# A change to a kernel

A Trainium2 kernel in Tile for eight cores. Each change is traced through the code before it is run; then its result is given, and at the end why.

## The inputs

From the reference program:

~~~python
kernel_name = 'mk_prb_d1_jaxref_r4_b4c94a'
~~~

The reference program's inputs, by name, type and shape, before any split over the cores:

~~~text
L0_attn_x: bfloat16 [4, 2048, 256]
L0_attn_Wq: bfloat16 [256, 256]
L0_attn_bq: bfloat16 [256]
L0_attn_Wk: bfloat16 [256, 256]
L0_attn_bk: bfloat16 [256]
L0_attn_Wv: bfloat16 [256, 256]
L0_attn_bv: bfloat16 [256]
L0_attn_Wp: bfloat16 [256, 256]
L0_attn_bp: bfloat16 [256]
L0_attn_bias_table: bfloat16 [499, 16]
L0_attn_temperature: bfloat16 [1]
L0_ffn_w1: bfloat16 [1024, 256]
L0_ffn_b1: bfloat16 [1024]
L0_ffn_w2: bfloat16 [256, 1024]
L0_ffn_b2: bfloat16 [256]
~~~

## The kernel

This version passes the check below.

~~~python
import numpy as np
import ml_dtypes
import concourse.bass as bass
import concourse.tile as tile
from concourse import mybir
from contextlib import ExitStack
FP = mybir.dt.float32
BF = mybir.dt.bfloat16
ALU = mybir.AluOpType
ACTF = mybir.ActivationFunctionType
AX = mybir.AxisListType
ET = mybir.EngineType
NTOK = 2048
EMB = 256
NH = 16
NHG = 4
NT = 16
WLEN = 768
SLOTS = 3
QB = [(0, 512), (512, 256), (768, 128), (896, 128)]
KORD = [0, 1, 2, 3, 4, 5, 8, 9, 10, 11, 12, 13, 6, 7, 14, 15]
BIAS = {(6, 0): 1, (7, 0): 0, (7, 1): 1, (14, 0): 3, (15, 0): 2, (15, 1): 3}
def input_shard_spec():
    return {"L0_attn_x": (("core_a", "core_b"), None, None)}
def kernel(tc, ins, outs):
    nc = tc.nc
    out = outs[0]
    pid = nc.partition_id()
    half = pid % 2
    ident_np = np.eye(128, dtype=np.float32).astype(ml_dtypes.bfloat16)
    ident_d = nc.inline_tensor(ident_np, name="ident_c")
    flip_d = nc.inline_tensor(np.ascontiguousarray(ident_np[::-1]), name="flip_c")
    scr = nc.dram_tensor("bias_scr", [NH, WLEN], BF)
    scr2 = nc.dram_tensor("bias_scr2", [NH, 512], BF)
    with ExitStack() as st:
        con = st.enter_context(tc.sbuf_pool(name="con", bufs=1))
        wk = st.enter_context(tc.sbuf_pool(name="wk", bufs=2))
        pp = st.enter_context(tc.sbuf_pool(name="pp", bufs=5))
        w1p = st.enter_context(tc.sbuf_pool(name="w1p", bufs=1))
        dr = st.enter_context(tc.tile_pool(name="dr", bufs=1, space=bass.MemoryType.DRAM))
        ps_s = st.enter_context(tc.psum_pool(name="ps_s", bufs=2))
        ps_a = st.enter_context(tc.psum_pool(name="ps_a", bufs=1))
        ps_m = st.enter_context(tc.psum_pool(name="ps_m", bufs=1))
        st.enter_context(tc.manual_schedule(engines={ET.Activation, ET.PE, ET.DVE, ET.Pool}))
        nc.scalar.preload_act_table_set("natural_log_exp_and_others")
        xo = con.tile([128, NT, EMB], BF, name="xo")
        xv = ins["L0_attn_x"][0].rearrange("(i two p) c -> two p i c", two=2, p=128)
        own = xv[bass.ds(half, 1)].rearrange("o p i c -> (o p) i c")
        oth = xv[bass.ds(1 - half, 1)].rearrange("o p i c -> (o p) i c")
        nc.sync.dma_start(out=xo[:, 0:2], in_=own[:, 0:2])
        nc.sync.dma_start(out=xo[:, 2:4], in_=own[:, 2:4])
        wraw = {}
        def load_w(nm, eng):
            t = con.tile([128, 2, EMB], BF, name="raw" + nm)
            eng.dma_start(out=t[:], in_=ins["L0_attn_" + nm].rearrange("(k p) c -> p k c", p=128))
            wraw[nm] = t
        load_w("Wk", nc.scalar)
        load_w("Wq", nc.scalar)
        ident = con.tile([128, 128], BF, name="ident")
        nc.scalar.dma_start(out=ident[:], in_=ident_d[:, :])
        brow = con.tile([1, 3, NH, 32], BF, name="brow")
        nc.gpsimd.memset(brow[:], 0.0)
        nc.gpsimd.memset(brow[:, 1, :, 16:17], 1.0)
        tmp1 = con.tile([128, 1], BF, name="tmp1")
        with nc.allow_non_contiguous_dma(reason="padded bias rows"):
            nc.scalar.dma_start(out=tmp1[:], in_=ins["L0_attn_temperature"][:].partition_broadcast(128))
            for k, nm in enumerate(("bq", "bk", "bv")):
                nc.sync.dma_start(out=brow[:, k, :, 0:16], in_=ins["L0_attn_" + nm].rearrange("(o h d) -> o h d", o=1, d=16))
            nc.sync.dma_start(out=xo[:, 4:8], in_=own[:, 4:8])
            load_w("Wv", nc.sync)
        nc.sync.dma_start(out=xo[:, 8:12], in_=oth[:, 0:4])
        tab = con.tile([128, 4, NH], BF, name="tab")
        tv = ins["L0_attn_bias_table"]
        nc.sync.dma_start(out=xo[:, 12:16], in_=oth[:, 4:8])
        flip = con.tile([128, 128], BF, name="flip")
        wpad = {}
        for nm in ("Wk", "Wq"):
            t = con.tile([128, 2, NH, 32], BF, name="pad" + nm)
            nc.gpsimd.memset(t[:], 0.0)
            wpad[nm] = t
        epsb = con.tile([128, 1], FP, name="epsb")
        nc.vector.memset(epsb[:], 1e-5)
        one1 = con.tile([1, 1], BF, name="one1")
        nc.vector.memset(one1[:], 1.0)
        ones = con.tile([128, 128], BF, name="ones")
        nc.vector.memset(ones[:], 1.0 / 1024.0)
        wz = con.tile([128, 512], BF, name="wz")
        nc.vector.memset(wz[:], 0.0)
        vt = con.tile([128, NT, NH, 32], BF, name="vt")
        nc.gpsimd.memset(vt[:, 0:4, :, 16:32], 1.0)
        wp_pad = con.tile([128, NHG, EMB], BF, name="wp_pad")
        w1n = con.tile([128, 8, EMB], BF, name="w1n")
        w2n = con.tile([128, 2, 1024], BF, name="w2n")
        bpb = con.tile([128, EMB], BF, name="bpb")
        b2b = con.tile([128, EMB], BF, name="b2b")
        b1b = con.tile([128, 8], BF, name="b1b")
        sc = con.tile([128, 1], FP, name="sc")
        bqk = con.tile([128, 3, NHG], FP, name="bqk")
        bqs = con.tile([128, NHG], FP, name="bqs")
        bv_b = con.tile([128, NHG], BF, name="bv_b")
        def later_loads():
            nc.sync.dma_start(out=tab[:, 0:3, :], in_=tv[0:384, :].rearrange("(k p) h -> p k h", p=128))
            nc.sync.dma_start(out=tab[0:115, 3, :], in_=tv[384:499, :])
            nc.sync.dma_start(out=flip[:], in_=flip_d[:, :])
            nc.sync.dma_start(out=w1n[:], in_=ins["L0_ffn_w1"].rearrange("(t p) c -> p t c", p=128))
            nc.sync.dma_start(out=w2n[:], in_=ins["L0_ffn_w2"].rearrange("(t p) c -> p t c", p=128))
            wpv = ins["L0_attn_Wp"].rearrange("(g j d) c -> j d g c", j=4, d=16)
            for j in range(4):
                nc.sync.dma_start(out=wp_pad[32 * j:32 * j + 16, :, :], in_=wpv[j])
            nc.sync.dma_start(out=bpb[:], in_=ins["L0_attn_bp"][:].partition_broadcast(128))
            nc.sync.dma_start(out=b2b[:], in_=ins["L0_ffn_b2"][:].partition_broadcast(128))
            with nc.allow_non_contiguous_dma(reason="tiny"):
                nc.sync.dma_start(out=b1b[:], in_=ins["L0_ffn_b1"].rearrange("(t p) -> p t", p=128))
        mv = con.tile([128, NT, 2], FP, name="mv")
        rstd = con.tile([128, NT], FP, name="rstd")
        xnT = con.tile([128, 2, NTOK], BF, name="xnT")
        kT = con.tile([128, NHG, NTOK], BF, name="kT")
        qT = con.tile([128, NHG, 1024], BF, name="qT")
        xns = {}
        def stats(i0, n):
            bs = [wk.tile([128, 6], FP, name="bs%d" % k) for k in range(n)]
            for k in range(n):
                nc.vector.bn_stats(bs[k][:], xo[:, i0 + k, :])
                if k:
                    nc.vector.bn_aggr(mv[:, i0 + k - 1, :], bs[k - 1][:])
            nc.vector.bn_aggr(mv[:, i0 + n - 1, :], bs[n - 1][:])
        def ln_rstd(i0, n):
            s = slice(i0, i0 + n)
            nc.scalar.activation(rstd[:, s], mv[:, s, 1], ACTF.Ln, bias=epsb[:])
            nc.scalar.activation(rstd[:, s], rstd[:, s], ACTF.Exp, scale=-0.5)
        def ln_apply(c, zs, eng):
            if c not in xns:
                xns[c] = wk.tile([128, 4, EMB], BF, name="xn")
            for z in zs:
                i = 4 * c + z
                eng.tensor_scalar(xns[c][:, z, :], xo[:, i, :], mv[:, i, 0:1], rstd[:, i:i + 1], op0=ALU.subtract, op1=ALU.mult)
        def transp(c, pool, nm, split=False):
            pt = pool.tile([128, 2, 512], BF, name=nm)
            for z in range(4):
                for k in range(2):
                    nc.tensor.transpose(pt[:, k, 128 * z:128 * z + 128], xns[c][:, z, 128 * k:128 * k + 128], ident[:])
                if split:
                    warm_up(1, 256)
            cs = slice(512 * c, 512 * c + 512)
            if split:
                nc.vector.tensor_copy(xnT[:, 0, cs], pt[:, 0, :])
                nc.scalar.copy(xnT[:, 1, cs], pt[:, 1, :])
            else:
                nc.vector.tensor_copy(xnT[:, :, cs], pt[:])
        def proj_mm(p, nm, g, cs):
            for k in range(2):
                nc.tensor.matmul(p, wpad[nm][:, k, 4 * g:4 * g + 4, :].rearrange("p h d -> p (h d)"), xnT[:, k, cs], start=(k == 0), stop=(k == 1))
        def proj_k(g, a, w):
            p = ps_m.tile([128, w], FP, name="M")
            proj_mm(p[:], "Wk", g, slice(a, a + w))
            nc.vector.tensor_scalar_add(kT[:, g, a:a + w], p[:], bqk[:, 1, g:g + 1])
        def proj_q(g, a, w):
            p = ps_m.tile([128, w], FP, name="M")
            proj_mm(p[:], "Wq", g, slice(a, a + w))
            nc.vector.tensor_scalar(qT[:, g, a:a + w], p[:], bqk[:, 0, g:g + 1], sc[:], op0=ALU.add, op1=ALU.mult)
        def proj_v(i):
            p = ps_m.tile([128, 2, EMB], FP, name="M")
            for z in range(2):
                for k in range(2):
                    nc.tensor.matmul(p[:, z, :], xnT[:, k, 128 * (i + z):128 * (i + z) + 128], wraw["Wv"][:, k, :], start=(k == 0), stop=(k == 1))
            nc.vector.tensor_copy(vt[:, i:i + 2, :, 0:16], p[:].rearrange("p z (h d) -> p z h d", d=16))
        biasT = con.tile([128, 4, NH, 128], BF, name="biasT")
        wext = con.tile([NH, WLEN], FP, name="wext")
        whl = con.tile([NH, WLEN], BF, name="whl")
        t498 = con.tile([NH, 1], FP, name="t498")
        def bias_prep():
            pb = ps_m.tile([NH, 512], BF, name="M")
            for k in range(4):
                nc.tensor.transpose(pb[:, 128 * k:128 * k + 128], tab[:, k, :], ident[:])
            nc.vector.tensor_copy(t498[:], pb[:, 498:499])
            nc.vector.tensor_scalar(whl[:, 0:499], pb[:, 0:499], t498[:], sc[0:NH, :], op0=ALU.subtract, op1=ALU.mult)
            nc.sync.dma_start(out=scr[:, :], in_=whl[:])
            nc.sync.dma_start(out=scr2[:, :], in_=whl[:, bass.ds(half * 256, 512)])
            sa, sb = scr[:, :], scr2[:, :]
            for blk in range(4):
                if blk < 2:
                    src = bass.AP(sa.tensor, 128 * (1 + 2 * blk), [[1, 128], [WLEN, NH], [1, 128]])
                else:
                    src = bass.AP(sb.tensor, 256 * (blk - 2), [[1, 128], [512, NH], [1, 128]])
                nc.sync.dma_start(out=biasT[:, blk], in_=src)
        alpha1 = con.tile([128, 8], FP, name="alpha1")
        b1 = con.tile([128, 8], FP, name="b1")
        w1T = con.tile([128, 2, 1024], BF, name="w1T")
        w2T = con.tile([128, 8, EMB], BF, name="w2T")
        al2 = con.tile([128, EMB], FP, name="al2")
        hT = con.tile([128, 8, 1024], BF, name="hT")
        base = con.tile([128, 8, EMB], FP, name="base")
        cb = con.tile([128, EMB], FP, name="cb")
        sg = w1p.tile([128, 8, EMB], BF, name="sg")
        sl = w1p.tile([128, 8, EMB], BF, name="sl")
        w2r = w1p.tile([128, 8, EMB], BF, name="w2r")
        bvr = con.tile([128, NHG, 128], BF, name="bvr")
        def f_alpha(z):
            nc.vector.tensor_reduce(alpha1[:, z:z + 1], w1n[:, z, :], axis=AX.X, op=ALU.add, apply_absolute_value=True)
            if z == 7:
                nc.vector.tensor_scalar_mul(alpha1[:], alpha1[:], 1.0 / EMB)
                nc.vector.tensor_copy(b1[:], b1b[:])
        def f_sign(dst, src, z):
            s = slice(2 * z, 2 * z + 2)
            nc.vector.tensor_scalar(sg[:, s, :], src[:, s, :], 0.0, None, op0=ALU.is_gt)
            nc.vector.tensor_scalar(sl[:, s, :], src[:, s, :], 0.0, None, op0=ALU.is_lt)
            nc.vector.tensor_sub(dst[:, s, :], sg[:, s, :], sl[:, s, :])
        def f_w1t(q):
            pt = ps_m.tile([128, 2, 256], BF, name="M")
            for k in range(2):
                for t in range(2):
                    nc.tensor.transpose(pt[:, k, 128 * t:128 * t + 128], sg[:, 2 * q + t, 128 * k:128 * k + 128], ident[:])
            nc.vector.tensor_copy(w1T[:, :, 256 * q:256 * q + 256], pt[:])
        def f_w2t(q):
            pt = ps_m.tile([128, 2, EMB], BF, name="M")
            for t in range(2):
                for d in range(2):
                    nc.tensor.transpose(pt[:, t, 128 * d:128 * d + 128], w2n[:, d, 128 * (2 * q + t):128 * (2 * q + t) + 128], ident[:])
            nc.vector.tensor_copy(w2r[:, 2 * q:2 * q + 2, :], pt[:])
        def f_abs(z):
            s = slice(2 * z, 2 * z + 2)
            nc.vector.tensor_mul(sg[:, s, :], w2T[:, s, :], w2r[:, s, :])
        part = {}
        down_done = set()
        def piece(key, n, z, shape, mm, done):
            if z == 0:
                part[key] = ps_m.tile(shape, FP, name="M")
            mm(part[key], z)
            if z == n - 1:
                done(part.pop(key))
        def f_al2(z):
            def mm(p, z):
                for t in (2 * z, 2 * z + 1):
                    nc.tensor.matmul(p[:], ones[:], sg[:, t, :], start=(t == 0), stop=(t == 7))
            piece("al2", 4, z, [128, EMB], mm, lambda p: nc.vector.tensor_copy(al2[:], p[:]))
        def f_cb():
            nc.vector.tensor_copy(bvr[:], bv_b[:].unsqueeze(2).to_broadcast([128, NHG, 128]))
            pc = ps_m.tile([128, EMB], FP, name="M")
            for g in range(NHG):
                nc.tensor.matmul(pc[:], bvr[:, g, :], wp_pad[:, g, :], start=(g == 0), stop=(g == NHG - 1))
            nc.vector.tensor_add(cb[:], pc[:], bpb[:])
            nc.vector.tensor_add(cb[:], cb[:], b2b[:])
            for i in range(8):
                nc.gpsimd.tensor_tensor(base[:, i, :], xo[:, i, :], cb[:], op=ALU.add)
        def f_up(t):
            p = ps_s.tile([128, 2, 512], FP, name="S")
            for c in range(2):
                for k in range(2):
                    nc.tensor.matmul(p[:, c, :], w1T[:, k, 128 * t:128 * t + 128], xnT[:, k, 512 * c:512 * c + 512], start=(k == 0), stop=(k == 1))
            nc.scalar.activation(hT[:, t, :].rearrange("p (c f) -> p c f", c=2), p[:], ACTF.Gelu, bias=b1[:, t:t + 1], scale=alpha1[:, t:t + 1])
        def f_down(i, z):
            def mm(p, z):
                for t in (2 * z, 2 * z + 1):
                    nc.tensor.matmul(p[:], hT[:, t, 128 * i:128 * i + 128], w2T[:, t, :], start=(t == 0), stop=(t == 7))
            def done(p):
                down_done.add(i)
                yb = wk.tile([128, EMB], FP, name="yb")
                nc.vector.tensor_mul(yb[:], p[:], al2[:])
                nc.gpsimd.tensor_tensor(base[:, i, :], base[:, i, :], yb[:], op=ALU.add)
            piece("down", 4, z, [128, EMB], mm, done)
        attT = con.tile([128, NHG, 1024], BF, name="attT")
        ob = con.tile([128, 8, EMB], BF, name="ob")
        mask = [16 + (i % 16) for i in range(32)]
        units = []
        for bi, (q0, qw) in enumerate(QB):
            m = 512 // qw
            for g in range(NHG):
                for kg in range(NT // m):
                    for j in range(4):
                        units.append((bi, g, kg, j))
        nb0 = NHG * NT * 4
        tiles = [units[i:min(i + SLOTS, nb0)] for i in range(0, nb0, SLOTS)]
        gelu_at = len(tiles)
        tiles += [units[i:i + SLOTS] for i in range(nb0, len(units), SLOTS)]
        state = {}
        fill = []
        ofill = []
        vfill = []
        def norm_piece(bi, g, accs, den, a, w):
            q0, qw = QB[bi]
            nc.vector.reciprocal(den[:, a:a + w], den[:, a:a + w])
            nc.vector.tensor_mul(attT[:, g, q0 + a:q0 + a + w], accs[:, a:a + w], den[:, a:a + w])
            if g == NHG - 1 and a + w == qw:
                for i in range(q0 // 128, (q0 + qw) // 128):
                    for z in range(2):
                        ofill.append(lambda i=i, z=z: out_tile(i, z))
                ofill.append(lambda: send_block(bi))
        def out_tile(i, z):
            assert i in down_done
            def mm(p, z):
                for g in (2 * z, 2 * z + 1):
                    nc.tensor.matmul(p[:], attT[:, g, 128 * i:128 * i + 128], wp_pad[:, g, :], start=(g == 0), stop=(g == NHG - 1))
            piece("out", 2, z, [128, EMB], mm, lambda p: nc.vector.tensor_add(ob[:, i, :], p[:], base[:, i, :]))
        def send_block(bi):
            q0, qw = QB[bi]
            i0, n = q0 // 128, qw // 128
            mine = ob[:, i0:i0 + n, :].rearrange("p i c -> p (i c)")
            every = dr.tile([128, 8, n * EMB], BF, name="every%d" % bi)
            with tc.collective(replica_groups=[list(range(8))], shared_outs=[every[:]], sems=1) as cc:
                (recv,) = cc.sems
                inc = cc.remote_dma_broadcast_einops(every[:], mine, remote_sem=recv, repeat="R p f -> S p R f")
                cc.wait_inc(recv, inc, acquire=[every[:]])
            ov = out.rearrange("b (i two p) c -> p b two i c", two=2, p=128)
            ev = every[:].rearrange("p (b two) (i c) -> p b two i c", two=2, c=EMB)
            for t in range(2):
                eng = nc.scalar if (bi == len(QB) - 1 and t) else nc.sync
                if n == 1:
                    eng.dma_start(out=ov[:, :, t, i0], in_=ev[:, :, t, 0])
                else:
                    for b in range(4):
                        eng.dma_start(out=ov[:, b, t, i0:i0 + n, :], in_=ev[:, b, t])
        def finish_head_group(bi, g):
            q0, qw = QB[bi]
            acc = state.pop((bi, g))
            accs = wk.tile([128, 512], FP, name="accs")
            den = wk.tile([128, 512], FP, name="den")
            nc.vector.tensor_copy(accs[:, 0:qw], acc[:, 0:qw])
            nc.vector.stream_shuffle(den[:, 0:qw], accs[:, 0:qw], mask)
            if bi == len(QB) - 1 and g == NHG - 1:
                for q in (vfill, ofill):
                    while q:
                        q.pop(0)()
                nc.scalar.activation(den[:, 0:qw], den[:, 0:qw], ACTF.Ln)
                nc.scalar.activation(den[:, 0:qw], den[:, 0:qw], ACTF.Exp, scale=-1.0)
                nc.vector.tensor_mul(attT[:, g, q0:q0 + qw], accs[:, 0:qw], den[:, 0:qw])
                for z in range(2):
                    out_tile(q0 // 128, z)
                send_block(bi)
                return
            for a in range(0, qw, 64):
                vfill.append(lambda a=a: norm_piece(bi, g, accs, den, a, 64))
        def emit_S(tu):
            S = ps_s.tile([128, SLOTS, 512], FP, name="S")
            for z in range(4):
                for s, (bi, g, kg, j) in enumerate(tu):
                    q0, qw = QB[bi]
                    m = 512 // qw
                    if z >= m:
                        continue
                    r = slice(32 * j, 32 * j + 32)
                    kt = KORD[kg * m + z]
                    nc.tensor.matmul(S[:, s, z * qw:(z + 1) * qw], kT[r, g, 128 * kt:128 * kt + 128], qT[r, g, q0:q0 + qw], start=True, stop=True, tile_position=(32 * j, 0))
            for s, (bi, g, kg, j) in enumerate(tu):
                q0, qw = QB[bi]
                m = 512 // qw
                for z in range(m):
                    kt = KORD[kg * m + z]
                    for il in range(2):
                        if (kt, il) in BIAS and q0 <= 128 * il < q0 + qw:
                            a = z * qw + 128 * il - q0
                            nc.tensor.matmul(S[:, s, a:a + 128], flip[:], biasT[:, BIAS[(kt, il)], 4 * g + j, :], start=False, stop=True, skip_group_check=True)
            return S
        def emit_exp(tu, S):
            P = pp.tile([128, SLOTS, 512], BF, name="P")
            n = len(tu)
            nc.scalar.activation(P[:, 0:n, :], S[:, 0:n, :], ACTF.Exp)
            return P
        def emit_AV(key, tu, P):
            bi, g = key
            q0, qw = QB[bi]
            m = 512 // qw
            if key not in state:
                state[key] = ps_a.tile([128, 512], FP, name="acc")
            acc = state[key]
            for z in range(m):
                for s, (ub, ug, kg, j) in enumerate(tu):
                    if (ub, ug) != key:
                        continue
                    n = kg * m + z
                    nc.tensor.matmul(acc[32 * j:32 * j + 32, 0:qw], vt[:, KORD[n], 4 * g + j, :], P[:, s, z * qw:(z + 1) * qw], start=(n == 0), stop=(n == NT - 1), tile_position=(0, 32 * j))
            if any(u[:2] == key and u[2] == NT // m - 1 and u[3] == 3 for u in tu):
                finish_head_group(bi, g)
                return True
            return False
        warm = ps_a.tile([128, 512], FP, name="acc")
        def warm_up(n, w=512):
            for _ in range(n):
                nc.tensor.matmul(warm[:, 0:w], ones[:], wz[:, 0:w], start=True, stop=True)
        warm_up(18)
        for nm in ("Wk", "Wq"):
            nc.scalar.copy(wpad[nm][:, :, :, 0:16], wraw[nm][:].rearrange("p k (h d) -> p k h d", d=16))
        stats(0, 4)
        ln_rstd(0, 4)
        nc.vector.tensor_scalar(sc[:], tmp1[:], 0.1, 10.0, op0=ALU.max, op1=ALU.min)
        nc.vector.reciprocal(sc[:], sc[:])
        nc.vector.tensor_scalar_mul(sc[:], sc[:], 1.0 / 16.0)
        pbias = ps_m.tile([128, 3, NHG], FP, name="M")
        for k in range(3):
            for g in range(NHG):
                nc.tensor.matmul(pbias[:, k, g:g + 1], brow[:, k, 4 * g:4 * g + 4, :].rearrange("o h d -> o (h d)"), one1[:], start=True, stop=True)
        ln_apply(0, range(4), nc.vector)
        nc.vector.tensor_copy(bqk[:], pbias[:])
        nc.vector.tensor_scalar_mul(bqs[:], bqk[:, 0, :], sc[:])
        transp(0, ps_s, "S", split=True)
        nc.vector.tensor_copy(bv_b[:], pbias[:, 2, :])
        pk = ps_s.tile([128, SLOTS, 512], FP, name="S")
        warm_up(2)
        proj_mm(pk[:, 1, :], "Wq", 0, slice(0, 512))
        proj_mm(pk[:, 0, :], "Wk", 0, slice(0, 512))
        stats(4, 4)
        ln_rstd(4, 4)
        nc.scalar.activation(qT[:, 0, 0:256], pk[:, 1, 0:256], ACTF.Identity, bias=bqs[:, 0:1], scale=sc[:])
        nc.vector.tensor_scalar(qT[:, 0, 256:512], pk[:, 1, 256:512], bqk[:, 0, 0:1], sc[:], op0=ALU.add, op1=ALU.mult)
        nc.scalar.activation(kT[:, 0, 0:128], pk[:, 0, 0:128], ACTF.Identity, bias=bqk[:, 1, 0:1])
        nc.vector.tensor_scalar_add(kT[:, 0, 128:512], pk[:, 0, 128:512], bqk[:, 1, 0:1])
        nc.gpsimd.memset(tab[:], 0.0)
        nc.gpsimd.memset(wp_pad[:], 0.0)
        later_loads()
        def dve_pool_apply(c, nd):
            ln_apply(c, range(nd), nc.vector)
            ln_apply(c, range(nd, 4), nc.gpsimd)
        def late_memsets():
            nc.gpsimd.memset(vt[:, 4:16, :, 16:32], 1.0)
            nc.gpsimd.memset(whl[:], 0.0)
        slot = {
            0: [lambda: None, lambda: dve_pool_apply(1, 1), lambda: proj_v(0), lambda: stats(8, 1)],
            1: [late_memsets, lambda: proj_v(2), lambda: stats(9, 3)],
            2: [lambda: ln_rstd(8, 4), lambda: dve_pool_apply(2, 1)],
            3: [lambda: transp(1, ps_m, "M"), lambda: stats(12, 1)],
            4: [lambda: proj_k(0, 512, 512), lambda: stats(13, 1)],
            5: [lambda: proj_v(4), lambda: stats(14, 2)],
            6: [lambda: transp(2, ps_m, "M"), bias_prep],
            7: [lambda: proj_k(0, 1024, 512), lambda: ln_rstd(12, 4), lambda: dve_pool_apply(3, 1)],
            8: [lambda: proj_v(8)], 9: [lambda: proj_v(10)],
            10: [lambda: transp(3, ps_m, "M")], 11: [lambda: proj_k(0, 1536, 512)],
            12: [lambda: proj_v(12)], 13: [lambda: proj_v(6)], 14: [lambda: proj_v(14)],
        }
        def kq(g):
            return [lambda c=c: proj_k(g, 256 * c, 256) for c in range(8)] + [lambda c=c: proj_q(g, 256 * c, 256) for c in range(2)]
        kq1 = kq(1)
        fill += kq1[8:] + kq1[:8]
        fill += [lambda q=q: f_w1t(q) for q in range(4)] + kq(2)
        fill += [lambda q=q: f_w2t(q) for q in range(4)] + kq(3)
        late = [lambda z=z: f_al2(z) for z in range(4)] + [f_cb]
        fill += [lambda g=g, c=c: proj_q(g, 256 * c, 256) for g in range(4) for c in (2, 3)]
        vfill += [lambda z=z: f_sign(sg, w1n, z) for z in range(4)]
        vlate = [lambda z=z: f_alpha(z) for z in range(8)]
        vlate2 = [lambda z=z: f_sign(w2T, w2r, z) for z in range(4)] + [lambda z=z: f_abs(z) for z in range(4)] + [lambda: fill.extend(late)]
        fill2 = [lambda i=i, z=z: f_down(i, z) for i in range(8) for z in range(4)]
        pend = []
        for t, tu in enumerate(tiles):
            if t == gelu_at:
                while pend:
                    emit_AV(*pend.pop(0)[1:])
                while fill or vfill:
                    for q in (vfill, fill):
                        if q:
                            q.pop(0)()
                for u in range(8):
                    f_up(u)
                fill += fill2
            S = emit_S(tu)
            for fn in slot.get(t, []):
                if fn is slot[t][0] and t in (0, 2):
                    fn()
            P = emit_exp(tu, S)
            if t == 30:
                vfill += vlate
            if t == 52:
                vfill += vlate2
            closing = any(p[0] <= t - 2 and p[1] != pend[0][1] for p in pend) if pend else False
            if t >= 12 and vfill and not closing:
                vfill.pop(0)()
            done = False
            while pend and pend[0][0] <= t - 2 and not (done and pend[0][1] not in state):
                done = emit_AV(*pend.pop(0)[1:]) or done
            for fn in slot.get(t, []):
                if not (fn is slot[t][0] and t in (0, 2)):
                    fn()
            if t >= 15:
                first = [fill, ofill] if (len(fill) > 16 or "down" in part) else [ofill, fill]
                for q in first:
                    if q:
                        q.pop(0)()
                        break
            for key in sorted(set(u[:2] for u in tu)):
                pend.append((t, key, tu, P))
        while pend:
            emit_AV(*pend.pop(0)[1:])
            while vfill:
                vfill.pop(0)()
            while ofill:
                ofill.pop(0)()
~~~

## The check

Each version is built for the chip and then run in the instruction-level simulator with its race detector on. The run must end, and the outputs must be finite and agree with the reference within bounds. A version can fail by a data race, a semaphore race, a deadlock, NaN or inf, wrong values, a read of memory that it has not written, or a refusal by the build. The simulator fills memory that was never written with NaN and refuses most reads of bytes that still belong to an earlier tile. Tile gives a tile its slot at its first write; tiles of one tag take their slots in the order in which the code first writes them, while other ready work may be reordered; a deadlock over slots is found when the kernel is built.

## Change 1, to the kernel above

~~~diff
--- before.py
+++ after.py
@@ -88,6 +88,7 @@
         nc.vector.memset(wz[:], 0.0)
         vt = con.tile([128, NT, NH, 32], BF, name="vt")
         nc.gpsimd.memset(vt[:, 0:4, :, 16:32], 1.0)
+        nc.gpsimd.memset(vt[:, 4:16, :, 16:32], 1.0)
         wp_pad = con.tile([128, NHG, EMB], BF, name="wp_pad")
         w1n = con.tile([128, 8, EMB], BF, name="w1n")
         w2n = con.tile([128, 2, 1024], BF, name="w2n")
@@ -98,6 +99,10 @@
         bqk = con.tile([128, 3, NHG], FP, name="bqk")
         bqs = con.tile([128, NHG], FP, name="bqs")
         bv_b = con.tile([128, NHG], BF, name="bv_b")
+        whl = con.tile([NH, WLEN], BF, name="whl")
+        nc.gpsimd.memset(wp_pad[:], 0.0)
+        nc.gpsimd.memset(tab[:], 0.0)
+        nc.gpsimd.memset(whl[:], 0.0)
         def later_loads():
             nc.sync.dma_start(out=tab[:, 0:3, :], in_=tv[0:384, :].rearrange("(k p) h -> p k h", p=128))
             nc.sync.dma_start(out=tab[0:115, 3, :], in_=tv[384:499, :])
@@ -134,19 +139,12 @@
             for z in zs:
                 i = 4 * c + z
                 eng.tensor_scalar(xns[c][:, z, :], xo[:, i, :], mv[:, i, 0:1], rstd[:, i:i + 1], op0=ALU.subtract, op1=ALU.mult)
-        def transp(c, pool, nm, split=False):
-            pt = pool.tile([128, 2, 512], BF, name=nm)
+        def transp(c):
+            pt = ps_m.tile([128, 2, 512], BF, name="M")
             for z in range(4):
                 for k in range(2):
                     nc.tensor.transpose(pt[:, k, 128 * z:128 * z + 128], xns[c][:, z, 128 * k:128 * k + 128], ident[:])
-                if split:
-                    warm_up(1, 256)
-            cs = slice(512 * c, 512 * c + 512)
-            if split:
-                nc.vector.tensor_copy(xnT[:, 0, cs], pt[:, 0, :])
-                nc.scalar.copy(xnT[:, 1, cs], pt[:, 1, :])
-            else:
-                nc.vector.tensor_copy(xnT[:, :, cs], pt[:])
+            nc.vector.tensor_copy(xnT[:, :, 512 * c:512 * c + 512], pt[:])
         def proj_mm(p, nm, g, cs):
             for k in range(2):
                 nc.tensor.matmul(p, wpad[nm][:, k, 4 * g:4 * g + 4, :].rearrange("p h d -> p (h d)"), xnT[:, k, cs], start=(k == 0), stop=(k == 1))
@@ -165,8 +163,6 @@
                     nc.tensor.matmul(p[:, z, :], xnT[:, k, 128 * (i + z):128 * (i + z) + 128], wraw["Wv"][:, k, :], start=(k == 0), stop=(k == 1))
             nc.vector.tensor_copy(vt[:, i:i + 2, :, 0:16], p[:].rearrange("p z (h d) -> p z h d", d=16))
         biasT = con.tile([128, 4, NH, 128], BF, name="biasT")
-        wext = con.tile([NH, WLEN], FP, name="wext")
-        whl = con.tile([NH, WLEN], BF, name="whl")
         t498 = con.tile([NH, 1], FP, name="t498")
         def bias_prep():
             pb = ps_m.tile([NH, 512], BF, name="M")
@@ -304,11 +300,8 @@
             ev = every[:].rearrange("p (b two) (i c) -> p b two i c", two=2, c=EMB)
             for t in range(2):
                 eng = nc.scalar if (bi == len(QB) - 1 and t) else nc.sync
-                if n == 1:
-                    eng.dma_start(out=ov[:, :, t, i0], in_=ev[:, :, t, 0])
-                else:
-                    for b in range(4):
-                        eng.dma_start(out=ov[:, b, t, i0:i0 + n, :], in_=ev[:, b, t])
+                for b in range(4):
+                    eng.dma_start(out=ov[:, b, t, i0:i0 + n, :], in_=ev[:, b, t])
         def finish_head_group(bi, g):
             q0, qw = QB[bi]
             acc = state.pop((bi, g))
@@ -372,11 +365,11 @@
                 finish_head_group(bi, g)
                 return True
             return False
-        warm = ps_a.tile([128, 512], FP, name="acc")
         def warm_up(n, w=512):
             for _ in range(n):
                 nc.tensor.matmul(warm[:, 0:w], ones[:], wz[:, 0:w], start=True, stop=True)
-        warm_up(18)
+        warm = ps_a.tile([128, 512], FP, name="acc")
+        warm_up(15)
         for nm in ("Wk", "Wq"):
             nc.scalar.copy(wpad[nm][:, :, :, 0:16], wraw[nm][:].rearrange("p k (h d) -> p k h d", d=16))
         stats(0, 4)
@@ -390,39 +383,43 @@
                 nc.tensor.matmul(pbias[:, k, g:g + 1], brow[:, k, 4 * g:4 * g + 4, :].rearrange("o h d -> o (h d)"), one1[:], start=True, stop=True)
         ln_apply(0, range(4), nc.vector)
         nc.vector.tensor_copy(bqk[:], pbias[:])
+        nc.vector.tensor_copy(bv_b[:], pbias[:, 2, :])
         nc.vector.tensor_scalar_mul(bqs[:], bqk[:, 0, :], sc[:])
-        transp(0, ps_s, "S", split=True)
-        nc.vector.tensor_copy(bv_b[:], pbias[:, 2, :])
-        pk = ps_s.tile([128, SLOTS, 512], FP, name="S")
+        pts = [ps_s.tile([128, 512], BF, name="S") for _ in range(2)]
+        for z in range(4):
+            for k in range(2):
+                nc.tensor.transpose(pts[k][:, 128 * z:128 * z + 128], xns[0][:, z, 128 * k:128 * k + 128], ident[:])
         warm_up(2)
-        proj_mm(pk[:, 1, :], "Wq", 0, slice(0, 512))
-        proj_mm(pk[:, 0, :], "Wk", 0, slice(0, 512))
-        stats(4, 4)
-        ln_rstd(4, 4)
-        nc.scalar.activation(qT[:, 0, 0:256], pk[:, 1, 0:256], ACTF.Identity, bias=bqs[:, 0:1], scale=sc[:])
-        nc.vector.tensor_scalar(qT[:, 0, 256:512], pk[:, 1, 256:512], bqk[:, 0, 0:1], sc[:], op0=ALU.add, op1=ALU.mult)
-        nc.scalar.activation(kT[:, 0, 0:128], pk[:, 0, 0:128], ACTF.Identity, bias=bqk[:, 1, 0:1])
-        nc.vector.tensor_scalar_add(kT[:, 0, 128:512], pk[:, 0, 128:512], bqk[:, 1, 0:1])
-        nc.gpsimd.memset(tab[:], 0.0)
-        nc.gpsimd.memset(wp_pad[:], 0.0)
+        nc.scalar.copy(xnT[:, 1, 0:512], pts[1][:])
+        nc.vector.tensor_copy(xnT[:, 0, 0:512], pts[0][:])
+        pq = [ps_s.tile([128, 256], FP, name="S") for _ in range(2)]
+        pk = ps_m.tile([128, 512], FP, name="M")
+        for k in range(2):
+            for z in range(2):
+                nc.tensor.matmul(pq[z][:], wpad["Wq"][:, k, 0:4, :].rearrange("p h d -> p (h d)"), xnT[:, k, 256 * z:256 * z + 256], start=(k == 0), stop=(k == 1))
+        proj_mm(pk[:], "Wk", 0, slice(0, 512))
+        warm_up(3)
+        stats(4, 2)
+        nc.scalar.activation(qT[:, 0, 0:256], pq[0][:], ACTF.Identity, bias=bqs[:, 0:1], scale=sc[:])
+        nc.vector.tensor_scalar(qT[:, 0, 256:512], pq[1][:], bqk[:, 0, 0:1], sc[:], op0=ALU.add, op1=ALU.mult)
+        nc.vector.tensor_scalar_add(kT[:, 0, 0:128], pk[:, 0:128], bqk[:, 1, 0:1])
+        nc.vector.tensor_scalar_add(kT[:, 0, 128:512], pk[:, 128:512], bqk[:, 1, 0:1])
+        stats(6, 2)
         later_loads()
         def dve_pool_apply(c, nd):
             ln_apply(c, range(nd), nc.vector)
             ln_apply(c, range(nd, 4), nc.gpsimd)
-        def late_memsets():
-            nc.gpsimd.memset(vt[:, 4:16, :, 16:32], 1.0)
-            nc.gpsimd.memset(whl[:], 0.0)
         slot = {
-            0: [lambda: None, lambda: dve_pool_apply(1, 1), lambda: proj_v(0), lambda: stats(8, 1)],
-            1: [late_memsets, lambda: proj_v(2), lambda: stats(9, 3)],
-            2: [lambda: ln_rstd(8, 4), lambda: dve_pool_apply(2, 1)],
-            3: [lambda: transp(1, ps_m, "M"), lambda: stats(12, 1)],
-            4: [lambda: proj_k(0, 512, 512), lambda: stats(13, 1)],
-            5: [lambda: proj_v(4), lambda: stats(14, 2)],
-            6: [lambda: transp(2, ps_m, "M"), bias_prep],
+            0: [lambda: proj_v(0), lambda: ln_rstd(4, 4), lambda: dve_pool_apply(1, 1), lambda: stats(8, 1)],
+            1: [lambda: proj_v(2), lambda: stats(9, 2)],
+            2: [lambda: stats(11, 1)],
+            3: [lambda: transp(1), lambda: ln_rstd(8, 4), lambda: dve_pool_apply(2, 2)],
+            4: [lambda: proj_k(0, 512, 512), lambda: stats(12, 1)],
+            5: [lambda: proj_v(4), lambda: stats(13, 1)],
+            6: [lambda: stats(14, 2), bias_prep, lambda: transp(2)],
             7: [lambda: proj_k(0, 1024, 512), lambda: ln_rstd(12, 4), lambda: dve_pool_apply(3, 1)],
             8: [lambda: proj_v(8)], 9: [lambda: proj_v(10)],
-            10: [lambda: transp(3, ps_m, "M")], 11: [lambda: proj_k(0, 1536, 512)],
+            10: [lambda: transp(3)], 11: [lambda: proj_k(0, 1536, 512)],
             12: [lambda: proj_v(12)], 13: [lambda: proj_v(6)], 14: [lambda: proj_v(14)],
         }
         def kq(g):
@@ -448,11 +445,9 @@
                             q.pop(0)()
                 for u in range(8):
                     f_up(u)
+                nc.scalar.preload_act_table_set("natural_log_exp_and_others")
                 fill += fill2
             S = emit_S(tu)
-            for fn in slot.get(t, []):
-                if fn is slot[t][0] and t in (0, 2):
-                    fn()
             P = emit_exp(tu, S)
             if t == 30:
                 vfill += vlate
@@ -465,8 +460,7 @@
             while pend and pend[0][0] <= t - 2 and not (done and pend[0][1] not in state):
                 done = emit_AV(*pend.pop(0)[1:]) or done
             for fn in slot.get(t, []):
-                if not (fn is slot[t][0] and t in (0, 2)):
-                    fn()
+                fn()
             if t >= 15:
                 first = [fill, ofill] if (len(fill) > 16 or "down" in part) else [ofill, fill]
                 for q in first:
~~~

### Trace

1. Hunks, in order.
 - Pool memset of `vt[:, 4:16, :, 16:32]` moves to the setup.
 - `whl` is created earlier. The Pool memsets of `wp_pad`, `tab`, `whl` move to just before `later_loads` is defined.
 - `transp` loses `pool`, `nm`, `split` and always uses tag M.
 - `wext` and the old `whl` line go.
 - `send_block` loses its `n == 1` branch.
 - `warm` is created after `warm_up` is defined; 18 warm matmuls become 15.
 - Prologue: `bv_b` copy moves up; chunk 0 transposes go to two S tiles `pts`; Q goes to two S tiles `pq`; K goes to an M tile `pk`; `warm_up(3)` is added; `stats(4, 4)` splits; `ln_rstd(4, 4)` moves to the slot table.
 - The slot table is reordered and `late_memsets` goes.
 - A second `preload_act_table_set` follows the Gelu loop.
 - The early run of the first function in trips 0 and 2 goes.

2. Setup memsets. Does any DMA into `tab` or `wp_pad` come before its memset? The loads sit in `later_loads()`, called after the prologue, so the trace order is memset, then DMA, and Tile makes the sync queue wait. `tab[0:115, 3, :]` leaves rows 115 to 127 at 0.0, written by the memset. `tab` and `wp_pad` exist by name before the memsets. Closed by the position of the call `later_loads()`.

3. `vt` columns 16:32 are filled for tiles 0 to 3 and then 4 to 15, all on Pool. `proj_v` writes only `0:16`. Together they cover every byte that `emit_AV` reads through `vt[:, KORD[n], 4 * g + j, :]`. The last trip of `proj_v`, at t=14, writes 14 and 15. Nothing is missing.

4. `whl` is [16, 768] BF. `bias_prep` writes 0:499 and the DMAs read all 768 columns, or 512 from `half * 256`, ending at 512 or 768. The memset covers 499:768. `wext` has no other user. SBUF shrinks by its 3 KiB.

5. PSUM banks. S is three banks times two slots, acc one, M one: 8. `pts` tiles are 1 KiB, `pq` tiles 1 KiB, so the S maximum stays 6 KiB. `pk` is 512*4 = 2048 bytes, exactly the M bank. `pt` in `transp` is 2*512*2 = 2048 bytes. No growth.

6. Slot cycle in the prologue. First writes on tag S run pts[0], pts[1], pq[0], pq[1], S of t=0, S of t=1. PE writes pts with z outer, k inner; both slots are free. ACT copies pts[1], DVE copies pts[0]. The first Q matmul (k=0, z=0) needs pts[0] freed by the DVE copy; z=1 needs pts[1] freed by the ACT copy. Neither copy waits on a later PE instruction. pq[0] is freed by the ACT Identity, pq[1] by the DVE `tensor_scalar`. S of t=0 and t=1 then proceed. Could ACT be stuck earlier? Its earlier work is the `wpad` copies and `ln_rstd(0, 4)`, which depend on DMA, Pool memsets and DVE `stats(0, 4)`. No cycle.

7. Tag M: pbias, then pk. The readers of pbias are the copies to `bqk` and `bv_b`, both now before the pk matmuls on DVE. Had `bv_b` stood after the Q and K reads on DVE, pk would have waited on a DVE instruction behind readers of pk; it does not. pk is freed by the two `kT` adds, then `proj_v(0)` takes M. Clear.

8. Accumulation in `pq`. With k outer, two groups are open at once. The Trainium skill's PSUM page says a second `first_mm` in the same bank × quadrant clears the first group's bits. Are they in one bank? pq[0] and pq[1] are separate live tiles in separate S slots, hence separate banks. The `start` of pq[1] leaves the bits of pq[0] alone, and k=1 adds correctly. pk is in a third place. Closed by `for _ in range(2)` building two tiles with two slots.

9. Operands of the Q and K stage. `qT[:, 0, 0:256]` comes from pq[0] with bias `bqs` and scale `sc`, giving q*sc + bq*sc; columns 256:512 use (q + bq)*sc from pq[1]. pq[1] holds xnT columns 256:512 as `256 * z` says. `kT[:, 0, 0:512]` is written in two adds with `bqk[:, 1, 0:1]`. All scalars are written earlier on DVE. Equal values.

10. `warm`: `warm_up` is a closure, called only after `warm` is assigned. The added `warm_up(3)` writes the acc bank before the first `emit_AV` at t=2 creates the next acc tile, and each later first trip has `start=(n == 0)`. `wz` and `ones` are written. Nothing reads `warm`. Fine.

11. Statistics. `stats(4, 2)` writes mv 4, 5 and `stats(6, 2)` writes 6, 7, both before `ln_rstd(4, 4)` at t=0. mv 8 at t=0, 9 and 10 at t=1, 11 at t=2, then `ln_rstd(8, 4)` at t=3. mv 12 at t=4, 13 at t=5, 14 and 15 at t=6, then `ln_rstd(12, 4)` at t=7. Each index is written once before its read. The inner `bn_aggr` for n=1 and n=2 covers the last index.

12. `xn` slots (wk, two). xns[1] first written at t=0 uses the free slot; xns[2] at t=3 needs xns[0], read by prologue transposes; xns[3] at t=7 needs xns[1], read by `transp(1)` at t=3, earlier on PE. `transp(1)` waits for Pool rows 1 to 3, which wait on ACT's `ln_rstd(4, 4)` behind only exp 0. `transp(2)` at t=6 waits for xns[2] from t=3. No engine waits on something behind itself.

13. Does every K chunk arrive before its use? kT tile 4 is unit 16, tile trip 5; `proj_k(0, 512, 512)` is emitted at t=4. Tile 8 is n=6, unit 24, trip 8; projected at t=7 after `transp(2)` at t=6. Tile 12 is n=10, unit 40, trip 13; projected at t=11. Tile 6 needs biasT at unit 48, trip 16; `bias_prep` is at t=6. `proj_v(4)` at t=5 follows `transp(1)`; vt 4 is needed by the AV of trip 5, emitted at t=7.

14. t=6 now puts `bias_prep` before `transp(2)`. M passes proj_v(4), pb, pt. pb is read by the `t498` copy and the `whl` op, both on DVE right after; pt is then written. `tab` arrives by sync DMA with no dependence on later compute. No hang.

15. Scheduling of trips 0 and 2: the removed early calls were a no-op and `ln_rstd(8, 4)`, now at t=3. Nothing waits for it at t=2, since `dve_pool_apply(2, 2)` also moved to t=3.

16. `send_block` with n=1: `ov[:, b, t, i0:i0 + 1, :]` is [128, 1, 256]; `ev[:, b, t]` is [128, 1, 256]. b runs 0 to 3 and t 0 to 1, covering the 8 cores' rows. The reads follow `acquire=[every[:]]`. Same bytes in more DMAs.

17. The second preload. Could an Exp or Gelu meet the wrong set? It stands on ACT after eight Gelu activations in manual order, and following ACT work is Exp, Ln and copies. The ScalarE page says a missing function gives a wrong result without a fault, but also that a load is placed before every activation needing one, and that this set has exp and ln. Gelu is not used after it. The call form is the one already used at the start.

18. Weighing. No fault met. The riskiest new access is the interleaved accumulation in `pq`, closed by the two S slots in different banks; next is pk in M, closed by the `bv_b` copy standing before the readers of pk on DVE. The remaining doubt is the builder's treatment of the mid-kernel preload. A pass is forecast.

Verdict before the run: it passes the check (chance of passing: 90 in 100).

### Result

The version passed the check.

## Why change 1 passed

A near version deadlocked:

~~~text
concourse.bass_interp.DeadlockException: Deadlock detected!
Tile acc_357 (needed by I-358, InstMatmult from kernel.py::363) is waiting for a slot of tag 'acc' (without tag= or offset=, a tile's tag is its name) of pool 'ps_a' (bufs=1); all of that tag's slots are held by acc_201.
If the tiles on a line above must be live at the same time, raise bufs= for their tag or give some of them another tag.
Core 0, ins I-359, InstMatmult from kernel.py::363 deadlocked waiting for instruction I-358, InstMatmult from kernel.py::363 to start in instruction I-359
[cut]
~~~

From that version to this one:

~~~diff
--- before.py
+++ after.py
@@ -413,5 +413,5 @@
             0: [lambda: proj_v(0), lambda: ln_rstd(4, 4), lambda: dve_pool_apply(1, 1), lambda: stats(8, 1)],
             1: [lambda: proj_v(2), lambda: stats(9, 2)],
-            2: [lambda: stats(11, 1), lambda: warm_up(1)],
+            2: [lambda: stats(11, 1)],
             3: [lambda: transp(1), lambda: ln_rstd(8, 4), lambda: dve_pool_apply(2, 2)],
             4: [lambda: proj_k(0, 512, 512), lambda: stats(12, 1)],
~~~

The place most easily broken is the shared slot of tag `acc`. `ps_a` has `bufs=1`, and both `warm` and every accumulator from `state[key] = ps_a.tile([128, 512], FP, name="acc")` use that tag. The deciding rule comes from the message: a new tile waits while an earlier tile holds every slot of its tag. PE is listed in `manual_schedule`, so its instructions keep the written order.

In the passing version the last use of `warm` is the prologue's `warm_up(3)`. The first accumulator is written at t=2, when `pend[0][0] <= t - 2` admits trip 0. `warm` is then finished with and its slot can be freed.

The near version appends `warm_up(1)` to slot entry 2. Slot functions run after the `emit_AV` loop, so that matmul on `warm` stands behind the accumulator's first matmul on PE. The accumulator needs the slot that `warm` holds until the later matmul, and that matmul cannot start before the accumulator's. The message shows the wait: `acc_357`, needed by I-358, waits for the slot held by `acc_201`, and I-359 waits for I-358 to start. Both come from line 363, the matmul in `emit_AV`, so I-359 is the next accumulator matmul on PE. The added matmul stands behind both and is not named in the lines printed. `acc_201` is `warm`, the only tile of the tag written before the first accumulator. Removing `lambda: warm_up(1)` is the whole difference. The near version gives no program, so nothing of it reaches a chip.

The trace in hindsight. Step 10 decided it: `warm_up(3)` comes "before the first `emit_AV` at t=2". It did not say that a later use of `warm` would deadlock, and step 18 ranked `pq` and `pk` as riskier.

Step 11 is false in "The inner `bn_aggr` for n=1 and n=2 covers the last index": the inner call writes index `i0 + k - 1`, never the last, and for n=1 it does not run. The line after the loop covers the last index.

Step 17 is false in "following ACT work is Exp, Ln and copies": every `nc.scalar.copy` stands in the prologue. Later ACT work is Exp, Ln and four DMA issues of the last block.

The pass settles step 18's doubt about the builder and the second preload.

To carry over. When a warm-up or other call is moved or added in a manually scheduled kernel, check that the last use of its tile comes before the first write of the next tile of the same tag on that engine, if the pool has `bufs=1`.
